# A change to a kernel

A Trainium2 kernel in raw Bass. Each change is traced through the code before it is run; then its result is given, and at the end why.

## The kernel

This version passes the check below. Parts that the changes do not touch are left out, as marked.

~~~python
from contextlib import ExitStack
# ... lines 2 to 7 stand in the diff
ALU = mybir.AluOpType
ACT = mybir.ActivationFunctionType
AX = mybir.AxisListType
P = 128
D = 256
SLOTS = 8
SUPER = P * SLOTS
TYPES = 3
RELS = 6
H0 = 4
H3 = 8
DE = 64
U = 3
HW3 = D // H3 + 1
GAT_W = D + H3
MSG_W = GAT_W + H3 + 1
RAISE = 2.0 ** 100
ACC_W = D + 8
FAR = 8192.0
BIG = 1e30
NQ = 104
OPEN = P - NQ
UT = 2
KV_W = 2 * D + 8
SUM_W = D + RELS
ROUND = 1.5 * 2.0 ** 23
START = 16
LN_EPS = 1e-5
def ds(i, n):
    return bass.ds(i, n)
# ... lines 38 to 49 left out
def gnn(nc, a, out, n_nodes, n_edges):
    NPAD = a["x"].shape[0]
    EPAD = P * a["src"].shape[1]
    NB = NPAD // P
# ... lines 54 to 61 left out
    T_LANES = 2 * UT * H0 * RELS
    top = ExitStack()
    early = ExitStack()
    def sb(ctx, name, shape, dt=F32):
        return ctx.enter_context(nc.sbuf_tensor(name, shape, dt))
    def ps(ctx, name, shape):
        return ctx.enter_context(nc.psum_tensor(name, shape, F32))
# ... lines 69 to 93 left out
        def sb(self, name, shape, dt=F32):
            return sb(self.ctx, self.tag + name, shape, dt)
        def ps(self, name, shape):
            return ps(self.ctx, self.tag + name, shape)
# ... lines 98 to 102 left out
    type_rows_table = dram("type_rows_table", [TYPES, NPAD])
# ... lines 104 to 111 left out
    rstd = sb(top, "rstd", [P, NB])
    nmr = sb(top, "nmr", [P, NB])
    ident = sb(top, "ident", [P, P])
# ... lines 115 to 118 left out
    type_mask = sb(top, "type_mask", [P, TYPES, NB])
# ... lines 120 to 127 left out
    X = sb(hidden, "x_in", [P, NB, D])
    def block_of(b):
        return ds(b, 1)
    def prepare():
        with Stage(("consts", "stats_ready", "t_ready", "red_ready", "row_ready", "lo_ready",
# ... lines 133 to 176 left out
            with nc.Block() as block:
                @block.sync
                def _(sp):
# ... lines 180 to 184 left out
                    sp.dma_start(X[:, :, :], a["x"].rearrange("(b p) d -> p b d", p=P)).then_inc(S["loads"], 16)
                    with nc.allow_non_contiguous_dma(reason="one node type per partition"):
                        sp.dma_start(nt_i[:, :], a["ntype"].rearrange("(b p) -> p b", p=P)).then_inc(S["loads"], 16)
                    sp.dma_start(nt3_i[:, :], a["ntype"].partition_broadcast(TYPES)).then_inc(S["loads"], 16)
                    sp.dma_start(row_i[:, 0, 0:1], a["dst_row"][0:1].unsqueeze(0)).then_inc(S["loads"], 16)
                    sp.dma_start(row_i[:, 1, 0:1], a["dst_row"][0:1].unsqueeze(0)).then_inc(S["loads"], 16)
# ... lines 191 to 195 left out
                    sp.dma_start(acc_table[0:NPAD, :].rearrange("(b p) d -> p b d", p=P), NODE[:, :, 0:SUM_W]).then_inc(S["stored"], 16)
                    sp.dma_start(acc_table[NPAD:NPAD + P, :], NODE[:, 0, 0:SUM_W]).then_inc(S["stored"], 16)
                    sp.dma_start(q_table[NPAD:NPAD + P, :], NODE[:, 0, 0:D]).then_inc(S["stored"], 16)
                    sp.wait_ge(S["rel_ready"], START + 1)
                    sp.dma_start(dst_rel_table[:, :], dst_rel[:, :]).then_inc(S["stored"], 16)
                    sp.wait_ge(S["pens_ready"], START + 1)
                    sp.dma_start(pen_table[0:NS, :, :], pens[:, :, :]).then_inc(S["stored"], 16)
                    sp.dma_start(pen_table[NS:NS + 2 * U, :, :], pens[0:2 * U, :, :]).then_inc(S["stored"], 16)
                    sp.wait_ge(S["types_ready"], START + 1)
                    sp.dma_start(type_rows_table[:, :], nt3_f[:, :]).then_inc(S["stored"], 16)
                    sp.wait_ge(S["begins_ready"], START + 1)
                    sp.dma_start(first_table[:, :], first[:, :]).then_inc(S["stored"], 16)
                    sp.wait_ge(S["stored"], 16 * 8)
# ... lines 209 to 226 left out
                def _(dve):
# ... lines 228 to 248 left out
                    v.tensor_reduce(least[:, 1, :], by_tile(dz[:, :]), AX.X, ALU.max).then_inc(S["stats_ready"], 1)
# ... lines 250 to 257 left out
                    v.tensor_reduce(red[:, 1:2], psA[0:NS, P:2 * P], AX.X, ALU.max).then_inc(S["red_ready"], 1)
# ... lines 259 to 267 left out
                    half = SUPER // 2
# ... lines 269 to 283 left out
                    lo, hi, lof, hif, cnt, end, one, lo_q, hi_q, spare = (row[:, n, :] for n in range(10))
# ... lines 285 to 318 left out
                    v.tensor_tensor(by_tile(dst_rel[:, SLOTS:SLOTS + NT]), by_tile(db[:, :]), over_slots(psC[:, 0:NS]),
                                    ALU.subtract).then_inc(S["rel_ready"], 1)
                    v.tensor_scalar(minus_lo[:, 0:NS], psC[:, P:P + NS], -1.0, minus_p[:, :], ALU.mult, ALU.add)
                    link(v.tensor_tensor(by_tile(typed_rel[:, :]), by_tile(db[:, :]), over_slots(psC[:, P:P + NS]), ALU.subtract))
# ... lines 323 to 329 left out
                    def over_half(side):
                        return psF[:, side * 2 * P:(side + 1) * 2 * P].rearrange("p (h s) -> p s h", h=2)[:, 0:NS, :].unsqueeze(3).to_broadcast(
# ... lines 332 to 337 left out
                    link(v.memset(by_half(tmp[:, :])[:, :, 1, :], 2.0 * RELS))
                    link(v.tensor_tensor(code[:, :], code[:, :], tmp[:, :], ALU.add))
                    for side, at in enumerate((at_head, at_tail)):
                        link(v.scalar_tensor_tensor(tmp[:, :], code[:, :], float(RELS * side), typed_rel[:, :],
                                                    ALU.add, ALU.subtract))
# ... lines 343 to 346 left out
                    for t in range(TYPES):
                        v.tensor_scalar(type_mask[:, t, :], nt_f[:, :], float(t), None, ALU.is_equal)
                    v.tensor_scalar(nt3_f[:, :], nt3_f[:, :], iota_col[0:TYPES, :], None, ALU.is_equal).then_inc(S["types_ready"], 1)
# ... lines 350 to 353 left out
                def _(pe):
                    pe.wait_ge(S["consts"], START + 3)
                    pe.wait_ge(S["stats_ready"], START + 1)
                    nc.tensor.transpose(psA[0:NS, 0:P], least[:, 0, :], ident[:, :])
                    nc.tensor.transpose(psA[0:NS, P:2 * P], least[:, 1, :], ident[:, :]).then_inc(S["t_ready"], 1)
                    pe.wait_ge(S["red_ready"], START + 1)
                    for n in range(2):
                        last = nc.tensor.matmul(psB[0:1, n * P:n * P + NS], red[:, n:n + 1], ident[0:NS, 0:NS],
# ... lines 362 to 364 left out
                    for j in range(SLOTS):
                        last = nc.tensor.transpose(psD[:, j * P:j * P + NS],
                                                   begins[:, j * P:(j + 1) * P],
                                                   ident[0:NS, 0:NS])
                    last.then_inc(S["first_cols"], 1)
                    pe.wait_ge(S["ends_ready"], START + 1)
                    for n in range(4):
                        last = nc.tensor.matmul(psF[:, n * P:n * P + NS], ends_cols[:, n // 2, n % 2, :], ident[0:NS, 0:NS],
# ... lines 373 to 375 left out
                    for n, low in enumerate((2, 7)):
# ... lines 377 to 380 left out
    def block_stats(dve, link, values, stat, mv):
        v = nc.vector
        with dve.Fori(0, NB // GROUP) as g:
            link.turn()
            for n in range(GROUP):
                last = v.bn_stats(stat[:, n, :], values[:, ds(g * GROUP + n, 1), 0:D].squeeze(1))
            link(last)
            for n in range(GROUP):
                last = v.bn_aggr(mv[:, n, :], stat[:, n, :])
            link(last)
            link(v.tensor_copy(mean_var[:, ds(g * GROUP, GROUP), :], mv[:, :, :]))
        link.turn()
    def norm_stats():
        with Stage(("var_ready", "std_ready", "link_dve")) as st:
            stat = st.sb("stat", [P, GROUP, 6])
            std = st.sb("std", [P, NB])
            mv = st.sb("mv", [P, GROUP, 2])
            S = st.sem
            with nc.Block() as block:
                @block.vector
                def _(dve):
                    v = nc.vector
                    link = Link(dve, S["link_dve"])
                    block_stats(dve, link, X, stat, mv)
                    v.tensor_scalar(std[:, :], mean_var[:, :, 1], LN_EPS, None, ALU.add).then_inc(S["var_ready"], 1)
                    dve.wait_ge(S["std_ready"], START + 1)
                    link(v.reciprocal(rstd[:, :], std[:, :]))
                    link(v.scalar_tensor_tensor(nmr[:, :], mean_var[:, :, 0], -1.0, rstd[:, :], ALU.mult, ALU.mult))
                @block.scalar
                def _(act):
                    act.wait_ge(S["var_ready"], START + 1)
# ... lines 412 to 455 stand in the diff
                                         a["rel_pri"][:, h].partition_broadcast(64)).then_inc(S["rel_in"], 16)
                    with sp.Fori(0, NB) as b:
                        sp.wait_ge(S["rel_a"], START + 2 * b + 2)
                        sp.wait_ge(S["rel_v"], START + 2 * b + 2)
                        sp.dma_start(kv_table.rearrange("(r n) d -> n r d", r=RELS)[ds(b * P, P), :, :],
                                     rows[:, :, :]).then_inc(S["k_out"], 16)
                        sp.dma_start(q_table[ds(b * P, P), :], NODE[:, block_of(b), 0:D].squeeze(1)).then_inc(S["k_out"], 16)
                        sp.wait_ge(S["k_out"], 32 * b + 32)
                        sp.sem_inc(S["stored"], 1)
# ... lines 465 to 499 stand in the diff
                    finish_block(NB - 1, False)
                @block.vector
# ... lines 502 to 539 stand in the diff
                        pe.wait_ge(S["kvT"], START + b)
                        for lo, hi in ((0, 512), (512, 3 * D)):
                            for t in range(TYPES):
                                for c in range(2):
                                    nc.tensor.matmul(psY[:, lo:hi], hT[:, 2 * t + c, :], w3[:, c, t, lo:hi],
                                                     start=(t == 0 and c == 0), stop=False)
                            pe.wait_ge(S["hot"], START + b + 1)
                            last = nc.tensor.matmul(psY[:, lo:hi], hot3[:, :], b3[:, lo:hi],
                                                    start=False, stop=True)
                        last.then_inc(S["qkv"], 1)
                        if ahead:
                            transposed(b + 1)
                        pe.wait_ge(S["kv"], START + 2 * b + 2)
                        for q in range(4):
                            last = nc.tensor.transpose(psY[:, q * P:(q + 1) * P], kv[:, q * P:(q + 1) * P], ident[:, :])
                        last.then_inc(S["kvT_ps"], 1)
                        pe.wait_ge(S["kvT"], START + b + 1)
# ... lines 557 to 568 stand in the diff
                    finish_block(NB - 1, False)
    def gather_program(pool, S, table, idx, rows, stage_idx, used, per_super):
        with pool.Fori(0, PAIRS) as i:
            for u in range(2):
                pool.wait_ge(used, START + per_super * (2 * i + u - 1))
                hold(pool, held)
                nc.gpsimd.tensor_copy(stage_idx[:, u, :], idx[:, ds((2 * i + u) * SLOTS, SLOTS)]).then_inc(S["idx_staged"], 1)
                pool.wait_ge(S["idx_staged"], START + 2 * i + u + 1)
                hold(pool, held)
                for j in range(SLOTS):
                    pool.indirect_dma_start(
                        out=rows[:, u * SLOTS + j, :], out_offset=None, in_=table,
                        in_offset=bass.IndirectOffsetOnAxis(ap=stage_idx[:, u, j:j + 1], axis=0),
                    ).then_inc(row_sems[u * SLOTS + j], 16)
    slot_landed = [top.enter_context(nc.semaphore(f"slot{n}")) for n in range(2 * U)]
    group_passes = [0]
    def slot_rows_in(eng, slot, i):
        eng.wait_ge(slot_landed[slot], 16 * SLOTS * (i + 1 + TURNS * group_passes[0]))
    row_sems = [top.enter_context(nc.semaphore(f"row{n}")) for n in range(2 * SLOTS)]
    passes = [0]
    held = top.enter_context(nc.semaphore("held"))
    def rows_in(eng, i, u, slots=range(SLOTS)):
        for j in slots:
            eng.wait_ge(row_sems[u * SLOTS + j], 16 * i + 16 + 16 * PAIRS * passes[0])
    BOUNDED = "the work table holds numbers that prepare() works out and clamps"
    def work_of(eng, row):
        _, values = nc.values_load_multi_w_load_instructions(
            work[0:1, ds(row, 1), :].squeeze(1), engines=[eng.engine], min_val=0, max_val=NS * NB,
# ... lines 597 to 602 left out
    def one_hot(out, rel, columns=None):
        return nc.vector.tensor_tensor(out, rel.unsqueeze(2).to_broadcast([P, SLOTS, P]),
                                       (iota_row[:, :] if columns is None else columns).unsqueeze(1).to_broadcast([P, SLOTS, P]), ALU.is_equal)
    def gather_groups(pool, S, table, idx, rows, stage_idx, freed, lead, read, per_group):
        nc.gpsimd.tensor_copy(stage_idx[:, 0, :], idx[:, 0:U * SLOTS]).then_inc(S["idx_staged"], 1)
        with pool.Fori(0, TURNS) as i:
            for g in range(2):
                q = 2 * i + g
                pool.wait_ge(S["idx_staged"], START + q + 1)
                for u in range(U):
# ... lines 613 to 615 left out
                    for j in range(SLOTS):
                        pool.indirect_dma_start(
                            out=rows[:, slot, j, :], out_offset=None, in_=table,
# ... lines 619 to 625 left out
    T_SLOTS = 6
# ... lines 627 to 629 left out
    def typed_pass():
        HALF = SLOTS // 2
        G = H0 * RELS
        HS = SUPER // 2
        WT = 2 * UT * H0
        BACK = WT + T_LANES
        with Stage(("idx_staged", "hotrow", "expanded", "x_hotrow", "x_expanded", "expand_read", "rows_read", "scored",
                    "to_scan_ps", "deltas", "exped", "totalled", "back_ps", "messages", "onehot", "x_onehot", "summed",
                    "x_summed", "opened", "x_opened", "ready", "link_dve", "link_act"),
                   ("dst0", "dst1", "q0", "q1", "xq", "pens_in", "acc0", "acc1", "x_acc", "open0", "open1", "ends_out")) as st:
            S = st.sem
            rows = st.sb("rows", [P, T_SLOTS, SLOTS, KV_W])
# ... lines 642 to 645 left out
            hot = st.sb("hot", [P, UT, SLOTS, P])
# ... lines 647 to 655 left out
            att = st.sb("att", [P, UT, 2, HALF, H0])
            mine = st.sb("mine", [P, UT, 2, HALF, RELS])
# ... lines 658 to 661 left out
            rel = st.sb("rel", [P, SLOTS])
# ... lines 663 to 686 left out
            with nc.Block() as block:
# ... lines 688 to 714 left out
                def _(sp):
# ... lines 716 to 736 left out
                    def store(q, u):
# ... lines 738 to 745 left out
                        sp.dma_start(open_table[ds(s, 1), :, :].squeeze(0), outs[NQ:P, u, :]).then_inc(S[f"open{u}"], 16)
# ... lines 747 to 802 left out
                def _(dve):
# ... lines 804 to 819 left out
                    def spread_types(q):
# ... lines 821 to 824 left out
                        wide = [P, HALF, H0, RELS]
# ... lines 826 to 832 left out
                    def make_hot(q, u):
# ... lines 834 to 838 left out
                        one_hot(hot[:, u, :, :], typed_rel[:, ds(s * SLOTS, SLOTS)], columns).then_inc(S["onehot"], 1)
                    def extra_hots(q, u):
# ... lines 841 to 843 left out
                        with dve.If(more):
                            link(v.tensor_copy(rel[:, :], typed_rel[:, ds(s * SLOTS, SLOTS)]))
                            with dve.Fori(x0, x1) as x:
# ... lines 847 to 850 left out
                                one_hot(xhot[:, :, :], rel[:, :]).then_inc(S["x_onehot"], 1)
# ... lines 852 to 854 left out
                    def segment_maxima(q):
# ... lines 856 to 862 left out
                        v.scalar_tensor_tensor(lanes, seg[:, :], -0.5 * BIG, lanes, ALU.max, ALU.subtract).then_inc(S["deltas"], 1)
# ... lines 864 to 872 left out
                    def edge_weights(q):
                        dve.wait_ge(S["back_ps"], START + q + 1)
                        wide = [P, HALF, H0, RELS]
# ... lines 876 to 924 left out
                def _(act):
# ... lines 926 to 937 left out
                    def make_extra_hotrows(q, u):
# ... lines 939 to 951 left out
                        nc.scalar.copy(mark[:, u:u + 1], ones_col[:, :]).then_inc(S["rows_read"], 1)
                    def take_sums(q, u):
# ... lines 954 to 959 left out
                        nc.scalar.copy(outs[:, u, :], psM[u][:, 0:SUM_W]).then_inc(S["opened"], 1)
                        with act.If(more):
                            with act.Fori(x0, x1) as x:
# ... lines 963 to 965 left out
                                nc.scalar.copy(x_outs[:, :], psM[u][:, 0:SUM_W]).then_inc(S["x_opened"], 1)
                    def exponentials(q):
# ... lines 968 to 970 left out
                        nc.scalar.activation(ex[:, :], lanes, ACT.Exp, scale=-1.0).then_inc(S["exped"], 1)
# ... lines 972 to 988 left out
                def _(pe):
# ... lines 990 to 1014 left out
                    def scatter(q, u, slot):
# ... lines 1016 to 1021 left out
                        sum_up(psM[u], hot[:, u, :, :], slot).then_inc(S["summed"], 1)
# ... lines 1023 to 1059 left out
    def typed_combine():
        G = H0 * RELS
        with Stage(("flags", "flag_rows", "coefs", "coef_cols", "comb", "hot", "summed", "added", "link_dve", "link_act",
                    "acted"), ("loads", "values", "node_in")) as st:
            S = st.sem
            SIDES = 4
# ... lines 1066 to 1075 left out
            hot = st.sb("hot", [NS, 2, SIDES, P])
# ... lines 1077 to 1079 left out
            with nc.Block() as block:
                @block.sync
                def _(sp):
                    sp.dma_start(NODE[:, :, 0:SUM_W], acc_table[0:NPAD, :].rearrange("(b p) d -> p b d", p=P)).then_inc(S["node_in"], 16)
# ... lines 1084 to 1092 left out
                    sp.dma_start(X[:, :, :], a["x"].rearrange("(b p) d -> p b d", p=P)).then_inc(S["values"], 16)
# ... lines 1094 to 1107 left out
                def _(dve):
# ... lines 1109 to 1135 left out
                    v.tensor_tensor(run[:, :], tops, run[:, :], ALU.subtract).then_inc(S["coefs"], 1)
# ... lines 1137 to 1157 left out
                    for b in range(NB):
# ... lines 1159 to 1162 left out
                        last.then_inc(S["hot"], 1)
# ... lines 1164 to 1171 left out
                def _(pe):
# ... lines 1173 to 1181 left out
                    for b in range(NB):
                        pe.wait_ge(S["hot"], START + b + 1)
# ... lines 1184 to 1192 left out
    def weighted_pass(table):
        with Stage(("idx_staged", "onehot", "x_onehot", "summed", "x_summed", "x_added", "added", "link_dve")) as st:
            S = st.sem
            rows = st.sb("rows", [P, 2 * U, SLOTS, D])
            stage_idx = st.sb("stage_idx", [P, 2, U * SLOTS], I32)
            rel = st.sb("rel", [P, SLOTS])
            hot = st.sb("hot", [P, U, SLOTS, P])
# ... lines 1200 to 1202 left out
            with nc.Block() as block:
# ... lines 1204 to 1244 left out
                def _(pe):
# ... lines 1246 to 1249 left out
                    with pe.Fori(0, TURNS) as i:
                        for n in range(2 * U):
# ... lines 1252 to 1256 left out
                            sum_up(psM[n % 2], hot[:, n % U, :, :], n).then_inc(S["summed"], 1)
# ... lines 1258 to 1262 left out
    def edge_mlp_pass():
        with Stage(("onehot", "x_onehot", "pre_ps", "pre", "gate", "rT_ps", "rT", "core", "msg", "summed", "added", "x_summed",
# ... lines 1265 to 1267 left out
            LATE = 2
            G_DEEP = SLOTS
            HALF = SLOTS // 2
            table_tile = st.sb("table_tile", [P, 1])
            rows = st.sb("rows", [P, 2 * SLOTS, 2 * D])
            stage_idx = st.sb("stage_idx", [P, 2, SLOTS], I32)
            rel = st.sb("rel", [P, SLOTS])
            hot = st.sb("hot", [P, SLOTS, P])
# ... lines 1276 to 1287 left out
            psR = [st.ps(f"psR{n}", [P, 512]) for n in range(2)]
            psC = [st.ps(f"psC{n}", [P, 512]) for n in range(2)]
            psM = st.ps("psM", [P, 512])
            with nc.Block() as block:
# ... lines 1292 to 1295 left out
                def _(sp):
                    for lo in (0, DE):
                        sp.dma_start(wb[lo:lo + DE, 0:D], a["l2_w1"][D:D + DE, :]).then_inc(S["w_in"], 16)
                        sp.dma_start(wb[lo:lo + DE, D:2 * D], a["l2_wg"][D:D + DE, :]).then_inc(S["w_in"], 16)
                    sp.dma_start(w2[:, :, :], a["l2_w2"].rearrange("(c p) d -> p c d", p=P)).then_inc(S["w_in"], 16)
                    sp.dma_start(b2[:, :], a["l2_b2"].partition_broadcast(P)).then_inc(S["w_in"], 16)
                    view = a["ea"].rearrange("(s p j) d -> p s (j d)", p=P, j=SLOTS)
                    sp.dma_start(ea[:, 0, :], view[:, 0, :]).then_inc(S["ea0"], 16)
                    with sp.Fori(0, PAIRS) as i:
                        for u in range(2):
                            s = 2 * i + u
                            sp.wait_ge(S["eaT_ps"], START + s)
                            sp.dma_start(ea[:, 1 - u, :], view[:, ds(s + 1, 1), :].squeeze(1)).then_inc(S[f"ea{1 - u}"], 16)
                    sp.wait_ge(S["ea0"], 16 * PAIRS + 16)
                @block.vector
                def _(dve):
# ... lines 1312 to 1316 left out
                    last.then_inc(S["zeroed"], 1)
                    dve.wait_ge(S["zeroed"], START + 1)
                    dve.wait_ge(S["w_in"], 96)
                    with dve.Fori(0, PAIRS) as i:
                        for u in range(2):
# ... lines 1322 to 1324 left out
                            for k in range(HALF):
# ... lines 1326 to 1336 left out
                                for y in range(2):
                                    q, half = (2 * k + y - 2 * LATE) % SLOTS, u if k >= LATE else 1 - u
# ... lines 1339 to 1343 left out
                                if k == 0:
# ... lines 1345 to 1347 left out
                                    one_hot(hot[:, :, :], rel[:, :]).then_inc(S["onehot"], 1)
                                if k == HALF - 1:
# ... lines 1350 to 1353 left out
                                    with dve.If(more):
                                        with dve.Fori(x0, x1) as x:
                                            link.turn()
                                            link(v.tensor_scalar(rel[:, :], rel[:, :], -float(P), None, ALU.add))
                                            one_hot(xhot[:, :, :], rel[:, :]).then_inc(S["x_onehot"], 1)
# ... lines 1359 to 1363 left out
                def _(act):
                    link = Link(act, S["link_act"])
                    def copy_ea(buf):
                        nc.scalar.copy(eaT[:, buf, :, :].rearrange("d t e -> d (t e)"), psEA[:, :]).then_inc(S["eaT"], 1)
                    act.wait_ge(S["zeroed"], START + 1)
                    act.wait_ge(S["eaT_ps"], START + 1)
                    copy_ea(0)
                    with act.Fori(0, PAIRS) as i:
                        link.turn()
                        link(nc.scalar.activation(table_tile[:, :], table_tile[:, :], ACT.Sigmoid))
                        for u in range(2):
                            s = 2 * i + u
                            for k in range(HALF):
# ... lines 1377 to 1383 left out
                                for y in range(2):
                                    act.wait_ge(S["rT_ps"], START + t + y + 1)
                                    act.wait_ge(S["core"], START + t + y - 1)
                                    nc.scalar.activation(rT[:, (2 * k + y - 2) % DEEP, :, :].rearrange("p c e -> p (c e)"),
                                                         psR[y][:, 0:2 * P], ACT.Relu).then_inc(S["rT"], 1)
# ... lines 1389 to 1392 left out
                def _(pe):
# ... lines 1394 to 1402 left out
                    pe.wait_ge(S["zeroed"], START + 1)
                    pe.wait_ge(S["ea0"], 16)
                    transpose_ea(0)
                    with pe.Fori(0, PAIRS) as i:
                        for u in range(2):
                            s = 2 * i + u
                            x0, x1, _, more = work_of(pe, s)
                            for k in range(HALF):
# ... lines 1411 to 1414 left out
                                for y in range(2):
                                    lo = y * DE
# ... lines 1417 to 1437 left out
                                if k == LATE:
# ... lines 1439 to 1442 left out
                                    sum_up(psM, hot, 1 - u).then_inc(S["summed"], 1)
# ... lines 1444 to 1450 left out
    def normed(act, out_tile, b, scale=None, bias=None):
        return nc.scalar.activation(out_tile, X[:, block_of(b), :].squeeze(1), ACT.Relu, bias=nmr[:, ds(b, 1)], scale=rstd[:, ds(b, 1)])
    def finish_typed():
        with Stage(("prep", "sk", "tm", "tT_ps", "tT", "trans", "h", "mixed", "var", "std", "norm_ready", "normed",
# ... lines 1455 to 1467 left out
            hot3 = st.sb("hot3", [TYPES, P])
            tT = st.sb("tT", [P, 2 * TYPES, P])
            type_rows = st.sb("type_rows", [TYPES, NPAD])
# ... lines 1471 to 1478 left out
            psT = st.ps("psT", [P, 1024])
            psY = st.ps("psY", [P, 512])
            psG = st.ps("psG", [P, 512])
            with nc.Block() as block:
                @block.sync
                def _(sp):
# ... lines 1485 to 1490 left out
                    sp.dma_start(skip[:, :], a["skip"].partition_broadcast(P)).then_inc(S["w_in"], 16)
                    sp.dma_start(type_rows[:, :], type_rows_table).then_inc(S["w_in"], 16)
                @block.scalar
                def _(act):
# ... lines 1495 to 1497 left out
                    with act.Fori(0, NB) as b:
                        for t in range(TYPES):
                            last = nc.scalar.activation(tm[:, t, :], NODE[:, block_of(b), 0:D].squeeze(1), ACT.Copy,
                                                        scale=rn3[:, t, ds(b, 1)])
                        last.then_inc(S["tm"], 1)
                        act.wait_ge(S["trans"], START + b)
                        nc.scalar.copy(hot3[:, :], type_rows[:, ds(b * P, P)]).then_inc(S["hot"], 1)
                        act.wait_ge(S["tT_ps"], START + b + 1)
                        nc.scalar.copy(tT[:, :, :].rearrange("p a c -> p (a c)"), psT[:, 0:6 * P]).then_inc(S["tT"], 1)
                        normed(act, h[:, block_of(b), :].squeeze(1), b).then_inc(S["h"], 1)
# ... lines 1508 to 1510 left out
                    with act.Fori(0, NB) as b:
                        act.wait_ge(S["affine"], START + b)
                        nc.scalar.copy(hot3[:, :], type_rows[:, ds(b * P, P)]).then_inc(S["hot"], 1)
                        nc.scalar.activation(NODE[:, block_of(b), 0:D].squeeze(1), NODE[:, block_of(b), 0:D].squeeze(1),
                                             ACT.Identity, bias=shift[:, ds(b, 1)], scale=rs[:, ds(b, 1)]).then_inc(S["normed"], 1)
                @block.vector
                def _(dve):
# ... lines 1518 to 1547 left out
                    with dve.Fori(0, NB) as b:
                        link.turn()
                        at = NODE[:, block_of(b), 0:D].squeeze(1)
                        dve.wait_ge(S["normed"], START + b + 1)
# ... lines 1552 to 1561 left out
                def _(pe):
                    pe.wait_ge(S["w_in"], 16 * 8)
                    with pe.Fori(0, NB) as b:
# ... lines 1565 to 1573 left out
                        pe.wait_ge(S["hot"], START + b + 1)
                        nc.tensor.matmul(psY[:, 0:D], hot3[:, :], ba[:, :], start=False,
                                         stop=True).then_inc(S["trans"], 1)
                    with pe.Fori(0, NB) as b:
                        pe.wait_ge(S["hot"], START + NB + b + 1)
                        pe.wait_ge(S["affine_used"], START + b)
                        nc.tensor.matmul(psG[:, :], hot3[:, :], gb[:, :], start=True, stop=True).then_inc(S["affine"], 1)
    def store_normed():
        with Stage(("h",), ("h_out",)) as st:
            S = st.sem
            h = st.sb("h", [P, NB, D])
            with nc.Block() as block:
                @block.scalar
                def _(act):
                    with act.Fori(0, NB) as b:
                        normed(act, h[:, block_of(b), :].squeeze(1), b).then_inc(S["h"], 1)
                @block.sync
                def _(sp):
                    with sp.Fori(0, NB) as b:
                        sp.wait_ge(S["h"], START + b + 1)
                        sp.dma_start(h_table[ds(b * P, P), :], h[:, block_of(b), :].squeeze(1)).then_inc(S["h_out"], 16)
                    sp.wait_ge(S["h_out"], 16 * NB)
    def finish_weighted():
        with Stage(("h", "hT_ps", "hT", "hid_ps", "hid", "y", "done"), ("w_in",)) as st:
# ... lines 1598 to 1603 left out
            hT = st.sb("hT", [P, 4, P])
            hid = st.sb("hid", [P, P])
            upd = st.sb("upd", [P, D])
            psT = st.ps("psT", [P, 512])
            psH = st.ps("psH", [P, P])
            psY = st.ps("psY", [P, D])
            with nc.Block() as block:
                @block.sync
                def _(sp):
# ... lines 1613 to 1615 left out
                    sp.dma_start(bm[:, :], a["l1_bm"].partition_broadcast(P)).then_inc(S["w_in"], 16)
                    sp.dma_start(bh[:, 0:1], a["l1_bn"].unsqueeze(1)).then_inc(S["w_in"], 16)
# ... lines 1618 to 1654 left out
    def edge_mlp_table():
        with Stage(("h", "hT_ps", "hT", "y", "rows"), ("w_in", "r_out")) as st:
            S = st.sem
            w = st.sb("w", [P, 2, 2 * D])
            bias = st.sb("bias", [P, 2 * D])
            h = st.sb("h", [P, D])
            hT = st.sb("hT", [P, 2, P])
            r = st.sb("r", [P, NB, 2 * D])
            psT = st.ps("psT", [P, 2 * P])
# ... lines 1664 to 1703 left out
    def finish_edge_mlp():
        with Stage(("h", "var", "std", "norm_ready", "normed", "link_dve"), ("w_in",)) as st:
# ... lines 1706 to 1715 left out
            wide = [P, NB, D]
# ... lines 1717 to 1750 left out
    def gat_tables(layer, dst_alpha, elu_source):
        with Stage(("h", "low", "low_exp", "elu", "hT_ps", "hT", "y", "rows", "alphas", "link_dve"), ("w_in", "r_out")) as st:
# ... lines 1753 to 1756 left out
            hT = st.sb("hT", [P, 2, P])
# ... lines 1758 to 1760 left out
            wide = r[:, :, 0:D].rearrange("p b (h c) -> p b h c", h=H3)
            psT = st.ps("psT", [P, 2 * P])
# ... lines 1763 to 1804 left out
                        v.tensor_copy(r[:, block_of(b), 0:D].squeeze(1), psY[:, :]).then_inc(S["rows"], 1)
# ... lines 1806 to 1828 left out
    def gat_pass(layer, dst_alpha):
        with Stage(("idx_staged", "scored", "hotrow", "expanded", "x_hotrow", "x_expanded", "to_scan_ps",
# ... lines 1831 to 1835 left out
            rows = st.sb("rows", [P, 2 * U, SLOTS, GAT_W])
# ... lines 1837 to 1840 left out
            hot = st.sb("hot", [P, U, SLOTS, P])
# ... lines 1842 to 1847 left out
            rel = st.sb("rel", [P, SLOTS])
# ... lines 1849 to 1865 left out
            with nc.Block() as block:
# ... lines 1867 to 1902 left out
                def _(dve):
# ... lines 1904 to 1924 left out
                    def add_scaled(sums, b, count):
                        at = NODE[:, ds(b, 1), :].squeeze(1).rearrange("p (h c) -> p h c", h=H3)
                        wide = [P, H3, HW3]
# ... lines 1928 to 2165 left out
    def gat_normalise(layer, last_layer):
        with Stage(("link_dve", "done"), ("w_in", "stored")) as st:
# ... lines 2168 to 2172 left out
            bias = bb[:, :].rearrange("p (h c) -> p h c", h=H3).unsqueeze(1).to_broadcast([P, NB, H3, HW3 - 1])
# ... lines 2174 to 2196 left out
    with top:
# ... lines 2198 to 2203 left out
        X = sb(top, "x_nodes", [P, NB, D])
# ... lines 2205 to 2240 left out
_BEHIND = {"src": SUPER, "dst": SUPER, "dst_row": SUPER, "etype": SUPER, "etype_row": SUPER, "weight": SUPER, "ea": SUPER}
_BY_TILE = ("src", "dst", "etype", "weight")
def kernel(**inputs):
# ... lines 2244 to 2248 left out
    def give(key, array):
        name = f"in_{key}"
        arrays[name] = array
        args[key] = nc.dram_tensor(name, array.shape, mybir.dt.from_np(array.dtype), kind="ExternalInput").ap()
    for key, name in _NAMES.items():
        give(key, np.ascontiguousarray(inputs[name]))
    for key, (name, unit) in _PADDED.items():
# ... lines 2256 to 2258 left out
        rows = -(-(array.shape[0] + _BEHIND.get(key, 0)) // unit) * unit + {"ea": SUPER, "dst_row": (2 * U + 1) * SUPER}.get(key, 0)
# ... lines 2260 to 2271 left out
~~~

## The check

Each version is built for the chip and then run in the instruction-level simulator with its race detector on. The run must end, and the outputs must be finite and agree with the reference within bounds. A version can fail by a data race, a semaphore race, a deadlock, NaN or inf, wrong values, a read of memory that it has not written, or a refusal by the build. The simulator fills memory that was never written with NaN and refuses most reads of bytes that still belong to an earlier tile.

## Change 1, to the kernel above

~~~diff
--- before.py
+++ after.py
@@ -2,6 +2,7 @@
 import concourse.bass as bass
 from concourse import mybir
 F32 = mybir.dt.float32
+F32R = mybir.dt.float32r
 BF16 = mybir.dt.bfloat16
 I32 = mybir.dt.int32
 U16 = mybir.dt.uint16
@@ -412,44 +413,55 @@
                     nc.scalar.activation(std[:, :], std[:, :], ACT.Sqrt).then_inc(S["std_ready"], 1)
     def typed_tables():
         with Stage(("masks", "hm", "hT_ps", "hT", "qkv", "kv", "kvT_ps", "kvT", "rel", "rel_a", "rel_v",
-                    "weights_ready", "hot", "stored", "link_dve", "zeroed"), ("w_in", "types_in", "rel_in", "k_out")) as st:
+                    "weights_ready", "hot", "stored", "link_dve", "zeroed", "b_ready"), ("w_in", "types_in", "b_in", "rel_in", "k_out")) as st:
             S = st.sem
             w3 = st.sb("w3", [P, 2, TYPES, 3 * D])
-            b3 = st.sb("b3", [TYPES, 3 * D])
-            rel = st.sb("rel", [P, 2, 2, RELS, P])
+            LOW = 32
+            BIAS = LOW + TYPES
+            b3 = st.sb("b3", [BIAS, 3 * D], F32R)
+            b_in = st.sb("b_in", [BIAS, 3 * D])
+            DK = D // H0
+            rel = st.sb("rel", [P, 2, 2, RELS, DK])
             pri = st.sb("pri", [P, 2, RELS])
-            rs3 = st.sb("rs3", [P, TYPES, NB])
-            nm3 = st.sb("nm3", [P, TYPES, NB])
-            hm = st.sb("hm", [P, TYPES, D])
-            hot3 = st.sb("hot3", [TYPES, P])
+            h = st.sb("h", [P, D])
+            hot3 = st.sb("hot3", [BIAS, P], F32R)
+            mask_rows = st.sb("mask_rows", [P, TYPES, NPAD])
             hT = st.sb("hT", [P, TYPES * 2, P])
             kv = st.sb("kv", [P, 2 * D])
             kvT = st.sb("kvT", [P, 4, P])
             rows = st.sb("rows_out", [P, RELS, KV_W])
-            type_rows = st.sb("type_rows", [TYPES, NPAD])
-            psT = st.ps("psT", [P, 1024])
+            type_rows = st.sb("type_rows", [BIAS, NPAD])
+            psT = st.ps("psT", [P, 2 * P])
             psY = st.ps("psY", [P, 1024])
             psR = [st.ps(f"psR{n}", [P, 1024]) for n in range(2)]
-            N_W = 9 * 2 + 3
+            N_W = 9 * 2
+            def head_rows(n, c):
+                return rows[:, :, n * D + c * P:n * D + (c + 1) * P].rearrange("p r (y d) -> p y r d", y=2)
+            def head_sums_of(c):
+                return psR[c][:, :].rearrange("p (y x) -> p y x", y=2)[:, :, 0:RELS * DK].rearrange("p y (r d) -> p y r d", r=RELS)
             with nc.Block() as block:
                 @block.gpsimd
                 def _(pool):
-                    nc.gpsimd.memset(rel[:, :, :, :, :], 0.0).then_inc(S["zeroed"], 1)
+                    nc.gpsimd.memset(b_in[:, :], 0.0)
+                    nc.gpsimd.memset(type_rows[:, :], 0.0).then_inc(S["zeroed"], 1)
                 @block.sync
                 def _(sp):
-                    sp.dma_start(type_rows[:, :], type_rows_table).then_inc(S["types_in"], 16)
+                    for t in range(TYPES):
+                        sp.dma_start(mask_rows[:, t, :], type_rows_table[t, :].partition_broadcast(P)).then_inc(S["types_in"], 16)
                     for n, w in enumerate(("wq", "wk", "wv")):
                         for t in range(TYPES):
                             for c in range(2):
                                 sp.dma_start(w3[:, c, t, n * D:(n + 1) * D],
                                              a[w][t, c * P:(c + 1) * P, :]).then_inc(S["w_in"], 16)
-                    for n, w in enumerate(("bq", "bk", "bv")):
-                        sp.dma_start(b3[:, n * D:(n + 1) * D], a[w]).then_inc(S["w_in"], 16)
                     sp.wait_ge(S["zeroed"], START + 1)
+                    for lo in (0, LOW):
+                        sp.dma_start(type_rows[lo:lo + TYPES, :], type_rows_table).then_inc(S["b_in"], 16)
+                        for n, w in enumerate(("bq", "bk", "bv")):
+                            sp.dma_start(b_in[lo:lo + TYPES, n * D:(n + 1) * D], a[w]).then_inc(S["b_in"], 16)
                     for h in range(H0):
                         half = slice((h % 2) * 64, (h % 2) * 64 + 64)
                         for n, w in enumerate(("rel_att", "rel_msg")):
-                            sp.dma_start(rel[half, n, h // 2, :, half],
+                            sp.dma_start(rel[half, n, h // 2, :, :],
                                          a[w][:, h, :, :].rearrange("r d e -> d r e")).then_inc(S["rel_in"], 16)
                         with nc.allow_non_contiguous_dma(reason="six priorities of a head"):
                             sp.dma_start(pri[half, h // 2, :],
@@ -465,35 +477,25 @@
                     sp.wait_ge(S["k_out"], 32 * NB)
                 @block.scalar
                 def _(act):
-                    act.wait_ge(S["masks"], START + 1)
-                    def masked(b):
-                        for t in range(TYPES):
-                            last = nc.scalar.activation(hm[:, t, :], X[:, block_of(b), :].squeeze(1), ACT.Relu,
-                                                        bias=nm3[:, t, ds(b, 1)], scale=rs3[:, t, ds(b, 1)])
-                        last.then_inc(S["hm"], 1)
+                    def normalised(b):
+                        act.wait_ge(S["hT_ps"], START + b)
+                        normed(act, h[:, :], b).then_inc(S["hm"], 1)
                     def types(b):
                         nc.scalar.copy(hot3[:, :], type_rows[:, ds(b * P, P)]).then_inc(S["hot"], 1)
-                    def masked_transposed(b):
-                        act.wait_ge(S["hT_ps"], START + b + 1)
-                        nc.scalar.copy(hT[:, :, :].rearrange("p a c -> p (a c)"), psT[:, 0:6 * P]).then_inc(S["hT"], 1)
                     def finish_block(b, ahead):
                         if ahead:
-                            masked(b + 1)
+                            normalised(b + 1)
                             act.wait_ge(S["qkv"], START + b + 1)
                             types(b + 1)
                         act.wait_ge(S["kvT_ps"], START + b + 1)
                         nc.scalar.copy(kvT[:, :, :].rearrange("p a c -> p (a c)"), psY[:, 0:4 * P]).then_inc(S["kvT"], 1)
-                        if ahead:
-                            masked_transposed(b + 1)
                         act.wait_ge(S["stored"], START + b)
                         for n in range(2):
                             act.wait_ge(S["rel"], START + 4 * b + 2 * n + 1)
-                            nc.scalar.copy(rows[:, :, n * D:n * D + P], psR[0][:, 0:RELS * P].rearrange(
-                                "p (r d) -> p r d", r=RELS)).then_inc(S["rel_a"], 1)
-                    masked(0)
-                    act.wait_ge(S["types_in"], 16)
+                            nc.scalar.copy(head_rows(n, 0), head_sums_of(0)).then_inc(S["rel_a"], 1)
+                    normalised(0)
+                    act.wait_ge(S["b_in"], 16 * 8)
                     types(0)
-                    masked_transposed(0)
                     if NB > 1:
                         with act.Fori(0, NB - 1) as b:
                             finish_block(b, True)
@@ -502,38 +504,47 @@
                 def _(dve):
                     v = nc.vector
                     link = Link(dve, S["link_dve"])
+                    def mask_turned(b):
+                        dve.wait_ge(S["hT_ps"], START + b + 1)
+                        wide = [P, TYPES, 2, P]
+                        v.tensor_tensor(hT[:, :, :].rearrange("p (t c) n -> p t c n", t=TYPES),
+                                        psT[:, :].rearrange("p (c n) -> p c n", c=2).unsqueeze(1).to_broadcast(wide),
+                                        mask_rows[:, :, ds(b * P, P)].unsqueeze(2).to_broadcast(wide), ALU.mult).then_inc(S["hT"], 1)
                     link(v.memset(rows[:, :, 2 * D:KV_W], 0.0))
                     for r in range(RELS):
                         v.memset(rows[:, r, 2 * D + r:2 * D + r + 1], 1.0)
-                    for t in range(TYPES):
-                        link(v.tensor_tensor(rs3[:, t, :], rstd[:, :], type_mask[:, t, :], ALU.mult))
-                        last = v.tensor_tensor(nm3[:, t, :], nmr[:, :], type_mask[:, t, :], ALU.mult)
-                        if t < TYPES - 1:
-                            link(last)
-                    last.then_inc(S["masks"], 1)
+                    dve.wait_ge(S["b_in"], 16 * 8)
+                    link(v.tensor_copy(b3[:, :], b_in[:, :]))
+                    v.tensor_tensor(b3[LOW:BIAS, :], b_in[LOW:BIAS, :], b3[LOW:BIAS, :].bitcast(F32), ALU.subtract).then_inc(S["b_ready"], 1)
+                    dve.wait_ge(S["types_in"], 16 * TYPES)
+                    mask_turned(0)
                     dve.wait_ge(S["rel_in"], 16 * 3 * H0)
                     link(v.tensor_scalar(pri[:, :, :], pri[:, :, :], 0.125, None, ALU.mult))
                     for c in range(2):
                         last = v.tensor_tensor(rel[:, 0, c, :, :], rel[:, 0, c, :, :],
-                                               pri[:, c, :].unsqueeze(2).to_broadcast([P, RELS, P]), ALU.mult)
+                                               pri[:, c, :].unsqueeze(2).to_broadcast([P, RELS, DK]), ALU.mult)
                         last.then_inc(S["weights_ready"], 1)
-                    with dve.Fori(0, NB) as b:
+                    def finish_block(b, ahead):
                         dve.wait_ge(S["qkv"], START + b + 1)
                         v.tensor_copy(kv[:, :], psY[:, D:3 * D]).then_inc(S["kv"], 1)
                         v.tensor_copy(NODE[:, block_of(b), 0:D].squeeze(1), psY[:, 0:D]).then_inc(S["kv"], 1)
+                        if ahead:
+                            mask_turned(b + 1)
                         dve.wait_ge(S["stored"], START + b)
                         for n in range(2):
                             dve.wait_ge(S["rel"], START + 4 * b + 2 * n + 2)
-                            v.tensor_copy(rows[:, :, n * D + P:(n + 1) * D], psR[1][:, 0:RELS * P].rearrange(
-                                "p (r d) -> p r d", r=RELS)).then_inc(S["rel_v"], 1)
+                            v.tensor_copy(head_rows(n, 1), head_sums_of(1)).then_inc(S["rel_v"], 1)
+                    if NB > 1:
+                        with dve.Fori(0, NB - 1) as b:
+                            finish_block(b, True)
+                    finish_block(NB - 1, False)
                 @block.tensor
                 def _(pe):
-                    pe.wait_ge(S["w_in"], 16 * N_W)
-                    pe.wait_ge(S["weights_ready"], START + 2)
                     def transposed(b):
                         pe.wait_ge(S["hm"], START + b + 1)
-                        for q in range(2 * TYPES):
-                            last = nc.tensor.transpose(psT[:, q * P:(q + 1) * P], hm[:, q // 2, (q % 2) * P:(q % 2 + 1) * P], ident[:, :])
+                        pe.wait_ge(S["hT"], START + b)
+                        for c in range(2):
+                            last = nc.tensor.transpose(psT[:, c * P:(c + 1) * P], h[:, c * P:(c + 1) * P], ident[:, :])
                         last.then_inc(S["hT_ps"], 1)
                     def finish_block(b, ahead):
                         pe.wait_ge(S["hT"], START + b + 1)
@@ -557,12 +568,16 @@
                         for n in range(2):
                             for c in range(2):
                                 pe.wait_ge(S["rel_v" if c else "rel_a"], START + 2 * b + n)
-                                for lo, hi in ((0, 4), (4, RELS)):
-                                    last = nc.tensor.matmul(psR[c][:, lo * P:hi * P], kvT[:, 2 * n + c, :],
-                                                            rel[:, n, c, lo:hi, :].rearrange("p r d -> p (r d)"),
+                                for y in range(2):
+                                    half = slice(y * DK, (y + 1) * DK)
+                                    last = nc.tensor.matmul(psR[c][:, y * 512:y * 512 + RELS * DK], kvT[half, 2 * n + c, :],
+                                                            rel[half, n, c, :, :].rearrange("p r d -> p (r d)"),
                                                             start=True, stop=True)
                                 last.then_inc(S["rel"], 1)
                     transposed(0)
+                    pe.wait_ge(S["w_in"], 16 * N_W)
+                    pe.wait_ge(S["b_ready"], START + 1)
+                    pe.wait_ge(S["weights_ready"], START + 2)
                     if NB > 1:
                         with pe.Fori(0, NB - 1) as b:
                             finish_block(b, True)
~~~

### Trace

1. Hunks in order.
   - `F32R` is added.
   - The Stage list gains `b_ready` and `b_in`.
   - `b3` becomes [35, 768] F32R. New buffers are `b_in` [35, 768], `h` [P, 256] and `mask_rows` [P, 3, NPAD]. `hot3` and `type_rows` grow to 35 partitions, and `rel` shrinks to [P,2,2,6,64]. `rs3`, `nm3` and `hm` go. `psT` shrinks to 256 columns, and `N_W` is 18.
   - Pool clears `b_in` and `type_rows`.
   - SP makes three mask broadcasts, two type loads and six bias loads, and fills dense `rel` blocks.
   - ACT normalises once per block and no longer copies `psT`. Its copy out of `psR[0]` takes a new view.
   - DVE rounds and splits the biases, masks the transposed block into `hT`, and peels its last block.
   - PE transposes two tiles instead of six, uses K=64 relation matmuls, and moves its start waits.

2. DMA counts. `w_in`: 3 weights × 3 types × 2 chunks = 18 = `N_W`. `types_in`: 3 broadcasts against `16 * TYPES`. `b_in`: 2 × (1 + 3) = 8 against `16 * 8`. `rel_in`: 4 × 3 = 12 against `16 * 3 * H0`. Each wait asks for the full total, so no partial arrival of one load can stand in for another.

3. Do the clears precede the loads? SP waits `zeroed` START+1 before the `b_in`/`type_rows` loads. Only the second Pool memset increments. The first covers the same partitions, so the same cores serve both. The Trainium skill's GPSIMD reference says a core begins instruction N+1 after its own share of N, so completion of the second on all cores implies the first. Rows 3..31 are zero, and rows 0..2 and 32..34 are loaded.

4. Bias split. `link(v.tensor_copy(b3, b_in))` rounds all 35 rows and is waited for. The subtract then writes b3[32:35] = b_in − rounded. Both SBUF inputs start at partition 32, the same quadrant, and the output has the identical footprint to in1. Rows 0..2 keep the high part. `b_ready` rises on the subtract, and PE waits for it before its first block. With `hot3` holding the type mask at 0..2 and 32..34, the matmul gives high + low, the full bias. NaN rows? None: `type_rows` is fully cleared, and `types` copies all 35 rows.

5. Legality of F32R. Both operands of the bias matmul are F32R, written by instructions with F32R output. Widths are 512 and 256, and the output is fp32. It joins a group begun by fp32 matmuls with `start=False`, so the written-bits are already set over those columns. No printed line contradicts the mix, and the Trainium skill does not say more on it.

6. `h` and `psT` handshake.
   - Block 0: `normalised(0)` waits `hT_ps` START, writes `h`, `hm`=17. PE `transposed(0)` waits `hm` 17 and `hT` 16, `hT_ps`=17. DVE `mask_turned(0)` waits 17, `hT`=17. PE's waits for `w_in`, `b_ready` and `weights_ready` stand after `transposed(0)`, so DVE's early `mask_turned(0)` is not blocked by them.
   - b=0 loop: ACT waits `hT_ps` 17, rewrites `h`, `hm`=18. PE finishes qkv(0), then `transposed(1)` waits `hm` 18 and `hT` 17, `hT_ps`=18. DVE waits `qkv` 17, copies, then waits `hT_ps` 18 and rewrites `hT`. The readers of `hT` ended with `qkv` 17.
   - Middle b=5: ACT waits 22, PE waits `hm` 23 and `hT` 22, DVE waits `hT_ps` 23. Same offsets.
   - Last: `finish_block(NB-1, False)` has no ahead part on any of the three engines. The totals match.

7. Is there a cycle? PE's `transposed(b+1)` needs ACT's `normalised(b+1)`, which stands first in ACT's block and needs only the transposes of b. DVE's `mask_turned(b+1)` stands after both `kv` copies, so PE's `kv` wait is fed. ACT's `kvT` copy needs `kvT_ps`, which does not need a later ACT action. The `rel` waits come after these on both readers. No cycle closes.

8. `hot3`: rewritten only after `qkv` START+b+1, read after `hot` START+b+1. The first write waits `b_in` 128, which covers `type_rows`.

9. Masking value. Previously the mask multiplied scale and bias before Relu. Now relu(x·rstd+nmr) is multiplied by a 0/1 mask, which gives the same result. `psT[c]` is [feature, node], and `mask_rows[:, t, node]` matches that orientation. Output order (t c) agrees with `hT[:, 2 * t + c]`. Only one input is PSUM, and there are three free dimensions. The local name `h` in SP's `for h in range(H0)` belongs to that function alone.

10. Relation matmuls. `rel[half, n, h // 2, :, :]` holds head 2c+y on partitions 64y..64y+63. `kvT[half, ...]` has the same partitions. Output column y·512 + r·64 + e, 384 wide. `head_sums_of` reads [P,2,6,64] with steps 512, 64, 1, and `head_rows` puts y·64+e within the c half. This reproduces the old block-diagonal result, and all of `rel` is written without the memset.

11. Could two row tiles collide? The PSUM page warns that different row tiles may not write one bank together. y=0 goes to the first 2 KiB of `psR[c]`, y=1 to the second. The next n reuses each bank with the same row tile, after `rel_a`/`rel_v` START+2b+n. If the tensors start on bank boundaries, no shared bank arises.

12. Do they start there? `psT` is now 1 KiB. Were PSUM tensors packed by bytes, `psY[:, 0:512]` would straddle a bank. The allocator is not shown. `edge_mlp_table` and `gat_tables` also have a `psT` of 256 columns, but the tensors beside it are left out. This stays an open risk, not a finding.

13. `rel` timing: DVE waits `rel_in` 192, scales `pri` linked, then scales both c and increments twice. PE waits START+2. The n=1 part is covered through DVE's wait.

14. Space: `mask_rows` takes 1.5 KiB per block of NPAD, while `rel` drops 6 KiB and `hm` 3 KiB goes. `typed_pass` already needs 97.5 KiB for `rows` alone. NB is not printed, so no total can be formed.

15. Weighing: no printed handshake, count or view fails. The riskiest new access is `mask_turned` rewriting `hT` and reading `psT`. It is closed by `dve.wait_ge(S["qkv"], START + b + 1)` ahead of it and by PE's `pe.wait_ge(S["hT"], START + b)`. The residual doubts are bank placement after the short `psT`, and the F32R rules of the builder. The forecast is a pass.

Verdict before the run: it passes the check (chance of passing: 80 in 100).

### Result

The version passed the check. It also gave the right result on a Trainium2 chip.

## Why change 1 passed

A near version deadlocked:

~~~text
DeadlockException: Deadlock detected!
simulate(): machine quiescent with 9 timeline(s) still parked — deadlock:
  Core 0: PE waits for DVE, DVE waits for PE.
  The program has branches, so an instruction said to be still to come may never run.
  Core 0: PE is stuck at I-752 (EventSemaphore, just before kernel.py:550): st3_weights_ready (Sem163) is 16 and must be >= 18. DVE I-694 (TensorTensor, kernel.py:524) would add 1, but comes 2 instructions after I-690, where DVE is stuck; 1 more instruction would add to it.
[cut]
~~~

From that version to this one:

~~~diff
--- before.py
+++ after.py
@@ -541,7 +541,4 @@
                 @block.tensor
                 def _(pe):
-                    pe.wait_ge(S["w_in"], 16 * N_W)
-                    pe.wait_ge(S["weights_ready"], START + 2)
-                    pe.wait_ge(S["b_ready"], START + 1)
                     def transposed(b):
                         pe.wait_ge(S["hm"], START + b + 1)
@@ -579,4 +576,7 @@
                                 last.then_inc(S["rel"], 1)
                     transposed(0)
+                    pe.wait_ge(S["w_in"], 16 * N_W)
+                    pe.wait_ge(S["b_ready"], START + 1)
+                    pe.wait_ge(S["weights_ready"], START + 2)
                     if NB > 1:
                         with pe.Fori(0, NB - 1) as b:
~~~

The place most exposed to a circular wait is the start of `typed_tables`. DVE now runs `mask_turned(0)` before it scales `rel`, and `mask_turned(0)` begins with `dve.wait_ge(S["hT_ps"], START + b + 1)`, which is 17. Only PE's `transposed(0)` raises `hT_ps`. The two `weights_ready` increments come later in DVE's program.

The passing version issues `transposed(0)` first and only then `pe.wait_ge(S["weights_ready"], START + 2)`. The transposes need `hm` 17 from ACT and `hT` 16, the start value. `hT_ps` therefore reaches 17, DVE passes, and `weights_ready` reaches 18.

The near version put the three PE waits ahead of `transposed(0)`. Its message shows PE stuck with `st3_weights_ready` at 16 and 18 needed, and DVE stuck at I-690 before I-694, which would add 1. The message does not name the semaphore at I-690, but it says that DVE waits for PE, and the `hT_ps` wait in `mask_turned(0)` is the only wait on PE that stands ahead of those increments in DVE's program.

In the kernel before the change, PE's early waits for `w_in` and `weights_ready` were harmless: DVE reached its `weights_ready` increments without needing anything from PE. The deciding rule comes from the code and the message: a wait must not precede the only increment that its own producer needs.

The trace in hindsight. The decision came in step 6, block 0: PE's three waits "stand after `transposed(0)`, so DVE's early `mask_turned(0)` is not blocked by them". That is the very order that the near version breaks. Step 15 ranks the later `hT`/`psT` handshake as riskiest instead, though its waits do close that risk. Recounted: 18 weight loads, 3 mask loads, 8 for `b_in`, 12 for `rel_in`, and 6 KiB saved in `rel`. Step 12 rested on the unshown allocator and step 14 on the unprinted NB. The build and simulator pass settle that space suffices and that the F32R operands are accepted. The correct chip result shows no harm there from bank placement or from mixing fp32 and F32R matmuls in one group.

To carry over. When a change makes an engine wait for another engine's output before it produces its own start-up values, check that the other engine issues that output before its waits for those values.
